# A change to a kernel

A Trainium2 kernel in raw Bass. Each change is traced through the code before it is run; then its result is given, and at the end why.

## The inputs

The reference program's inputs, by name, type and shape:

~~~text
x: float32 [64, 32, 512]
cond_128: float32 [64, 128]
fside_S_0: float32 [32]
L0_cond_W0: float32 [128, 128]
L0_cond_b0: float32 [128]
L0_cond_W1: float32 [128, 128]
L0_cond_b1: float32 [128]
L0_cond_W2: float32 [128, 8]
L0_cond_b2: float32 [8]
L0_cond_weight: float32 [8, 32, 32, 1]
L0_cond_bias_k: float32 [8, 32]
L0_ffn_W_gate: float16 [1792, 512]
L0_ffn_W_up: float16 [1792, 512]
L0_ffn_W_down: float16 [512, 1792]
L1_cond_weight: float32 [32, 8, 9]
L1_cond_c_weight: float32 [32, 128]
L1_ffn_W_base: float32 [512, 512]
L1_ffn_b_base: float32 [512]
L1_ffn_W_router: float32 [8, 512]
L1_ffn_A_stack: float32 [8, 16, 512]
L1_ffn_B_stack: float32 [8, 512, 16]
L2_cond_W0: float32 [128, 128]
L2_cond_b0: float32 [128]
L2_cond_W1: float32 [128, 128]
L2_cond_b1: float32 [128]
L2_cond_W2: float32 [128, 8]
L2_cond_b2: float32 [8]
L2_cond_weight: float32 [8, 32, 32, 1]
L2_cond_bias_k: float32 [8, 32]
L2_ffn_router_weight: float32 [64, 512]
L2_ffn_router_bias: float32 [64]
L2_ffn_expert_bias: float32 [64, 512]
L3_cond_W0: float32 [128, 128]
L3_cond_b0: float32 [128]
L3_cond_W1: float32 [128, 128]
L3_cond_b1: float32 [128]
L3_cond_W2: float32 [128, 8]
L3_cond_b2: float32 [8]
L3_cond_weight: float32 [8, 32, 32, 1]
L3_cond_bias_k: float32 [8, 32]
L3_ffn_weight: float32 [512, 512]
L3_ffn_bias: float32 [512]
L3_ffn_gate_w: float32 [8, 512]
L3_ffn_in_channel_scale: float32 [8, 512]
L3_ffn_out_channel_scale: float32 [8, 512]
~~~

## The kernel

This version passes the check below. Parts that the changes do not touch are left out, as marked.

~~~python
from contextlib import ExitStack
import concourse.bass as bass
from concourse import mybir
F32 = mybir.dt.float32
F32R = mybir.dt.float32r
ALU = mybir.AluOpType
ACT = mybir.ActivationFunctionType
AX = mybir.AxisListType.X
P = 128
D = 512
S = D // P
ROWS = 32
NB = 64
TB = P // ROWS
NT = NB // TB
GT = 4
G = NT // GT
GB = GT * TB
TOK = GT * P
K = 8
# ... lines 21 to 26 left out
E2 = 64
LOWEST = -3.0e38
E3 = 8
NPAD = 96
QUAD = 32
TAPS, PAD = 9, 4
# ... lines 33 to 37 left out
def build(nc, A, out):
    ctx = ExitStack()
    with ctx:
        def sb(name, shape, dt=F32):
            return ctx.enter_context(nc.sbuf_tensor(name, shape, dt))
        def sem(name):
            return ctx.enter_context(nc.semaphore(name))
        def views(t, *widths):
            at, out = 0, []
# ... lines 47 to 50 left out
        x_all = sb("x_all", [P, NT, D])
        xs = sb("xs", [P, GT, D])
        cT = sb("cT", [P, S, TOK])
        with ExitStack() as first:
            cS = [first.enter_context(nc.sbuf_tensor(f"cS{n}", [P, GT, D], F32)) for n in range(2)]
        c_hi = sb("c_hi", [P, S, TOK], F32R)
        c_lo = sb("c_lo", [P, S, TOK], F32R)
        with ExitStack() as first:
            def sb0(name, dt):
                return first.enter_context(nc.sbuf_tensor(name, [P, 2, TOK], dt))
# ... lines 61 to 63 left out
        agg = sb("agg", [P, 3, NT, ROWS])
# ... lines 65 to 83 left out
        wk, kbias, bmask, ident, cwT = views(pack_c, 3 * K * ROWS, 3 * ROWS, TB, P, ROWS)
# ... lines 85 to 94 left out
        stat = sb("stat", [P, 4, GT])
# ... lines 96 to 99 left out
        lg = sb("lg", [P, GT, E2])
# ... lines 101 to 104 left out
        with ExitStack() as first:
            def sb1(name, shape):
                return first.enter_context(nc.sbuf_tensor(name, shape, F32))
            war = sb1("war", [P, S, AR])
            wbase = sb1("wbase", [P, S, D])
            wlb = sb1("wlb", [P, D])
            bbase = sb1("bbase", [P, D])
            hm = sb1("hm", [P, GT, P])
# ... lines 113 to 119 stand in the diff
        lgT = lgT2[:, 0:P]
# ... lines 121 to 127 stand in the diff
        outc3 = sb("outc3", [P, D])
        rcat = sb("rcat", [P, GT, P])
        sgn = sb("sgn", [P, S, D], F32R)
# ... lines 131 to 136 stand in the diff
        bias_dram = nc.dram_tensor("bias_dram", (NB, 4, ROWS), F32).ap()
        ps = ctx.enter_context(nc.psum_tensor("ps", [P, 8, 512], F32))
        def bank(i):
            return ps[:, i, :]
# ... lines 141 to 143 left out
        blk_odd = prod[:].rearrange("p j k o -> p (j k o)")[:, 0:TOK].rearrange("p (j n) -> p j n", j=GT)
        bias_odd = prod[:].rearrange("p j k o -> p (j k o)")[:, TOK:2 * TOK]
        def bias_of(l, g):
            return bias_odd if l == 3 and g % 2 else bias_bc[:]
        def bias_ready(l, g):
            if l < 3:
                return s_bias_bc[l], 16 * (g + 1)
# ... lines 151 to 167 stand in the diff
        s_pack_b = sem("s_pack_b")
        s_pack_c = sem("s_pack_c")
# ... lines 170 to 179 left out
        s_weights23 = sem("s_weights23")
# ... lines 181 to 201 left out
        s_blk = [sem(f"s_blk{i}") for i in range(4)]
        s_cond_mm = [sem(f"s_cond_mm{i}") for i in range(4)]
        s_cT = [sem(f"s_cT{i}") for i in range(4)]
        s_product = [sem(f"s_product{i}") for i in range(4)]
        s_x_new = [sem(f"s_x_new{i}") for i in range(4)]
# ... lines 207 to 220 left out
        s_hmT = sem("s_hmT")
        s_base_bias = sem("s_base_bias")
# ... lines 223 to 228 left out
        s_share = sem("s_share")
        s_expert_rows = sem("s_expert_rows")
        s_wcat_turned = sem("s_wcat_turned")
        s_wT2 = sem("s_wT2")
        s_bias3_even = sem("s_bias3_even")
        s_bias3_odd = sem("s_bias3_odd")
# ... lines 235 to 248 stand in the diff
        s_logits3 = sem("s_logits3")
        s_shifted3 = sem("s_shifted3")
        s_exp3 = sem("s_exp3")
# ... lines 252 to 264 left out
        s_out = sem("s_out")
# ... lines 266 to 272 stand in the diff
        LOWS = (0, 2, 3, 1)
        def chunk_of(t, s):
# ... lines 275 to 296 stand in the diff
        STG = 16 * Q * DT
# ... lines 298 to 300 left out
        def _(sp):
# ... lines 302 to 306 left out
            sp.dma_start(xs[:], xd[:, 0:GT, :]).then_inc(s_staged[0], 16)
            def bias(l, g):
                if l == 3 and g == 0:
                    sp.wait_ge(s_cT[1], G * S)
# ... lines 311 to 313 left out
                elif l == 3:
                    sp.wait_ge(s_cT[3], (g - 1) * S)
                elif l > 0 or g > 0:
                    before, done = (l, g * S) if g else (l - 1, G * S)
                    sp.wait_ge(s_cT[before], done)
                src = bias_dram[g * GB:(g + 1) * GB, l, :].unsqueeze(0).broadcast_to([P, GB, ROWS])
                dst = bias_of(l, g).rearrange("p (b o) -> p b o", o=ROWS)
                sp.dma_start(dst, src).then_inc(bias_ready(l, g)[0], 16)
            def regroup(g):
                for r in range(2):
                    sp.wait_ge(s_y[r], 16 * 2 * (g + 1))
                if g:
                    sp.wait_ge(s_cond_mm[1], g * Q)
                for dt in range(DT):
                    at = 2 - (dt + 1) // 2
                    for q in range(Q):
                        src = y_dram[(dt + 1) % 2, g * GB:(g + 1) * GB, q * P // Q:(q + 1) * P // Q, :]
                        sp.dma_start(stg[dt * ROWS:(dt + 1) * ROWS, q, :, at:at + WIN],
                                     src.rearrange("b p c -> p b c")).then_inc(s_staged[1], 16)
            def put_back(g):
                for j in range(g * GT, (g + 1) * GT):
                    sp.wait_ge(s_parted, j + 1)
# ... lines 336 to 351 stand in the diff
            sp.dma_start(bias_dram, btab[:]).then_inc(s_bias_dram, 16)
            sp.wait_ge(s_bias_dram, 16)
            sp.wait_ge(s_slice[M - 1], 16)
            sp.dma_start(x_all[:], xd).then_inc(s_x, 16)
# ... lines 356 to 364 left out
            for g in range(1, G):
                bias(0, g)
                sp.wait_ge(s_cond_mm[0], g * S)
                sp.dma_start(xs[:], xd[:, g * GT:(g + 1) * GT, :]).then_inc(s_staged[0], 16)
# ... lines 369 to 374 left out
            for n in range(4):
                at, h, to = n * ROWS, n // 2, n % 2
# ... lines 377 to 415 left out
        def _(pool):
# ... lines 417 to 436 left out
            def block_diagonal(l, g):
# ... lines 438 to 444 left out
                dst = blk_of(l, g)
# ... lines 446 to 496 left out
            def base_bias(g):
                for j in range(g * GT, (g + 1) * GT):
                    pool.tensor_tensor(x_all[:, j, :], x_all[:, j, :], bbase[:], ALU.add).then_inc(s_base_bias, 1)
            pool.wait_ge(s_weights1, LOADS1)
            pool.wait_ge(s_parted, NT - GT)
# ... lines 502 to 505 left out
            pool.wait_ge(s_parted, NT)
            base_bias(G - 1)
            pool.wait_ge(s_weights23, LOADS23)
            pool.wait_ge(s_w_hi, 3)
            half = P // 2
            pool.wait_ge(s_base_bias, NT)
            for n, (w, src) in enumerate(((in_w, inc3), (out_w, outc3))):
# ... lines 513 to 515 left out
                pool.wait_ge(s_y[r], 16 * 2 * G)
# ... lines 517 to 533 stand in the diff
                    pool.wait_ge(s_scaled_hi, S * g + s + 1)
                    pool.tensor_tensor(lo[:, s], cT3(g)[:, s], hi[:, s].bitcast(F32), ALU.subtract).then_inc(s_scaled_lo_pool, 1)
            def bias_3(g):
                pool.wait_ge(s_cond_mm[3], S * (g + 1))
                pool.dma_start(x_all[:, g * GT:(g + 1) * GT, :], A["bias3"].unsqueeze(1).broadcast_to([P, GT, D]),
                               accum_op=ALU.add).then_inc(s_bias3[g], 16)
            def finish_3(g, js):
                pool.wait_ge(s_bias3[g], 16)
                for j in js:
                    pool.wait_ge(s_rescaled, g * GT + j + 1)
                    xg = x_all[:, g * GT + j, :]
                    pool.tensor_tensor(xg, xg, t1[:, j], ALU.add).then_inc(s_x_new[3], 1)
# ... lines 546 to 561 left out
        def _(pe):
            def mm(o, l, r, start=True, stop=True):
                return pe.matmul(o, l, r, start=start, stop=stop)
            def cols(j):
                return slice(j * P, (j + 1) * P)
# ... lines 567 to 570 left out
            for i in range(3):
                pe.wait_ge(s_gelu, i + 1)
                mm(bank(3 + i)[:, 0:NB], net_w1[:, i * HID:(i + 1) * HID], h1[:, i]).then_inc(s_mlp, 1)
            for i in range(3):
                pe.wait_ge(s_gelu, 3 + i + 1)
                mm(bank(6)[0:NB, i * K:(i + 1) * K], h2[:, i], net_w2[:, i * K:(i + 1) * K]).then_inc(s_mlp, 1)
# ... lines 577 to 580 left out
            mm(bank(3)[:, 0:NT * K], selrep, att_m[:, 0]).then_inc(s_att_spread, 1)
            pe.wait_ge(s_pack_c, 16)
            pe.transpose(bank(0)[:, 0:NB], att_m[:, 0], ident[0:NB, 0:NB]).then_inc(s_att_turned, 1)
            pe.wait_ge(s_att, 9)
            mm(bank(2)[:, 0:NT * K], strip2[:].rearrange("b c o -> b (c o)"), att_m[:, 1])
            mm(bank(2)[:, NT * K:2 * NT * K], selrep, att_m[:, 2]).then_inc(s_att_spread, 1)
            for i in (1, 2):
                ins = pe.transpose(bank(1)[:, (i - 1) * NB:i * NB], att_m[:, i], ident[0:NB, 0:NB])
            ins.then_inc(s_att_turned, 1)
            pe.wait_ge(s_terms, 1)
            mm(bank(0), ones[:], terms).then_inc(s_bias0, 1)
            def nothing():
                pass
            def cond_chunk(l, g, s, b):
                for j in range(GT):
# ... lines 596 to 604 stand in the diff
                for s, b in enumerate(banks):
                    before[s]()
                    cond_chunk(l, g, s, b)
            def gate_up(g, m):
# ... lines 609 to 618 left out
                if m == 0:
                    for s in range(S):
                        pe.wait_ge(s_c_hi, S * g + s + 1)
                        product(0, c_hi, s)
                        if s == 0:
                            pe.wait_ge(s_cT[0], S * g + 2)
# ... lines 625 to 669 left out
            for ready, js in ((s_blk_half, (0, 1)), (s_blk[0], (2, 3))):
                pe.wait_ge(ready, 1)
                for s in range(S):
                    for j in js:
                        ins = mm(bank(4 + s)[:, cols(j)], xs[:, j, cols(s)], blk[:, j])
                    if 3 in js:
                        ins.then_inc(s_cond_mm[0], 1)
# ... lines 677 to 687 left out
            def lora_a_router(g):
                pe.wait_ge(s_weights1, LOADS1)
                pe.wait_ge(s_cT[1], GT * g + GT)
                for j in range(GT):
                    for s in range(S):
                        ins = mm(bank(4 + j)[:, 0:AR], cT[:, s, cols(j)], war[:, s], s == 0, s == S - 1)
                ins.then_inc(s_lora_a, 1)
            def base(g, js, chunks=range(S)):
                for j in js:
                    for s in chunks:
                        mm(bank(j), cT[:, s, cols(j)], wbase[:, s], s == 0, False)
            def turn_hm(g, b):
# ... lines 700 to 708 stand in the diff
                pe.wait_ge(s_hm, g + 1)
# ... lines 710 to 713 left out
                conv(g + 1, Q - 1)
# ... lines 715 to 742 stand in the diff
                        ins = mm(bank(4)[h * E2:(h + 1) * E2, 0:2 * P], wr2[:, s, 0:E2], c[:, h], s == 0, s == S - 1)
                ins.then_inc(s_router2, 1)
            def turn_logits2(g):
                pe.wait_ge(s_lgT2, g + 1)
                for a in range(2):
                    ins = pe.transpose(bank(4)[:, (2 + a) * P:(3 + a) * P], lgT2[:, cols(a)], ident)
                ins.then_inc(s_logits2, 1)
# ... lines 750 to 829 stand in the diff
                    pe.wait_ge(s_osc, GT * g + j + 1)
                passes = [(part, s) for s in chunks for part in (hi, lo)]
                if j == 0:
                    passes = [(hi, s) for s in chunks] + [(lo, s) for s in LOWS]
                for part, s in passes:
                    if j == 0 and part is hi:
                        pe.wait_ge(s_scaled_hi, S * g + s + 1)
                    if j == 0 and part is lo:
                        pe.wait_ge(*low_written(g, s, s_scaled_lo_pool, s_scaled_lo_dve))
                    first, last = s == 0 and part is hi, s == (S - 1 if j else LOWS[-1]) and part is lo
                    ins = mm(bank(j), part[:, s, cols(j)], sgn[:, s], first, last)
                if last:
                    ins.then_inc(s_product[3], 1)
            def turn_routing(g):
                pe.wait_ge(s_rcat, g + 1)
                for j in range(GT):
                    ins = pe.transpose(routing_bank(g)[:, cols(j)], rcat[:, j], ident)
                ins.then_inc(s_rcat_turned, 1)
# ... lines 848 to 858 stand in the diff
                        pe.wait_ge(s_rescaled, GT * (g - 1) + j + 1)
                    mm(bank(j), wT[:, cols(j)], out_w[:]).then_inc(s_out_scale, 1)
            def cond3(g, second):
                free = [(lambda s=s: pe.wait_ge(s_scaled, S * (g - 1) + s + 1)) for s in POOL_LOWS]
                free += [(lambda s=s: pe.wait_ge(s_scaled_lo_dve, 2 * (g - 1) + s + 1)) for s in range(2)]
                cond(3, g, UPPER, [free[0], free[1], lambda: (second(), free[2]()), free[3]])
            lora_a_router(0)
            pe.wait_ge(s_x_new[0], G * GT)
# ... lines 867 to 869 left out
            for g in range(G - 1):
# ... lines 871 to 898 stand in the diff
                    sign_product(g, 1, (1, 2))
                    turn_logits3(g + 1)
# ... lines 901 to 911 stand in the diff
                else:
                    sign_product(g + 1, 0)
                    out_scales(g + 1, (3,))
            for j in range(1, GT - 1):
                sign_product(G - 1, j)
            pe.wait_ge(s_osc, NT)
            for h, n in enumerate(HALVES):
# ... lines 919 to 922 left out
                ins.then_inc(s_product[3], 1)
        @block.scalar
        def _(act):
            def copy(o, i):
                return act.activation(o, i, ACT.Copy)
# ... lines 928 to 931 left out
            for n, dst in enumerate((h1, h2)):
                for i in range(3):
                    at = 3 * n + i
# ... lines 935 to 952 left out
            def layer0(g, more):
                for m in range(M):
# ... lines 955 to 958 left out
                    copy(h_hi[:, m % 2], hff[:, m % 2]).then_inc(s_h_hi, 1)
# ... lines 960 to 963 left out
            copy(btab[:].rearrange("b l o -> b (l o)"), bank(1)[0:NB, 0:4 * ROWS]).then_inc(s_btab, 1)
            copy(biasN, bank(1)[:, P:P + NT]).then_inc(s_biasN, 1)
# ... lines 966 to 968 left out
            def exp(s_ready, s_done, g, width, to=ex):
                act.wait_ge(s_ready, g + 1)
                act.activation(to[:, :, 0:width], lg[:, :, 0:width], ACT.Exp).then_inc(s_done, 1)
            for g in range(G):
                exp(s_shifted1, s_exp1, g, E1)
                act.wait_ge(s_hm_turned, g + 1)
                copy(hmT[:], bank(4 if g < G - 1 else 3)).then_inc(s_hmT, 1)
                if g == 2:
                    act.wait_ge(s_weights23, LOADS23)
                    act.wait_ge(s_product[0], G * GT)
# ... lines 979 to 1037 stand in the diff
                act.wait_ge(s_rcat_turned, g + 1)
                copy(wT[:], routing_bank(g)).then_inc(s_wT3, 1)
                def high(n):
                    act.wait_ge(s_scaled, S * g + n + 1)
                    copy(halves(g)[0][:, n], chunk_of(cT3(g), n)).then_inc(s_scaled_hi, 1)
                def out_scale(j):
                    act.wait_ge(s_out_scale, GT * g + j + 1)
                    copy(osc[:, j], bank(j)).then_inc(s_osc, 1)
# ... lines 1046 to 1052 left out
                for n in range(1, S):
                    high(n)
# ... lines 1055 to 1061 stand in the diff
                return dve.tensor_tensor(o, a, b, op)
            dve.memset(scrap[:], 0.0).then_inc(s_set, 1)
# ... lines 1064 to 1067 left out
            tt(flat, bank(6)[0:NB, 0:3 * K], b2, ALU.add).then_inc(s_att, 1)
# ... lines 1069 to 1071 left out
            tt(att[:], att[:], st0[:, 0].unsqueeze(2).broadcast_to([NB, 3, K]), ALU.subtract).then_inc(s_att, 1)
            dve.wait_ge(s_aexp, 1)
            dve.tensor_reduce(st0[:, 0], att[:], AX, ALU.add).then_inc(s_att, 1)
# ... lines 1075 to 1077 left out
            tt(att[:], att[:], st0[:, 1].unsqueeze(2).broadcast_to([NB, 3, K]), ALU.mult).then_inc(s_att, 1)
# ... lines 1079 to 1088 left out
            for n in range(2):
                js = slice(n * GT // 2, (n + 1) * GT // 2)
# ... lines 1091 to 1105 left out
            def cond1(g):
# ... lines 1107 to 1111 left out
                def add(q):
# ... lines 1113 to 1123 left out
            def residual(l, g, js=range(GT)):
                for j in js:
                    dve.wait_ge(s_product[l], GT * g + j + 1)
                    xt = x_all[:, ds(g * GT + j, 1), :]
                    tt(xt, xt, bank(j).unsqueeze(1), ALU.add).then_inc(s_x_new[l], 1)
# ... lines 1129 to 1171 left out
            def route1(g):
# ... lines 1173 to 1177 left out
                tt(c, head, bc(stat[:, 0], E1), ALU.subtract).then_inc(s_shifted1, 1)
# ... lines 1179 to 1194 left out
                tt(hm[:].rearrange("p j (e r) -> p j e r", r=RANK), h,
                   c.unsqueeze(3).broadcast_to([P, GT, E1, RANK]), ALU.mult).then_inc(s_hm, 1)
            dve.memset(t8[:], -1.0).then_inc(s_set, 1)
            dve.wait_ge(s_set, 3)
            with dve.Fori(0, G - 1) as g:
                route1(g)
# ... lines 1201 to 1216 stand in the diff
                    ins = dve.max(m8[:, j], lt[:, j])
                link(ins, True)
                tt(lg[:], lt, bc(m8[:, :, 0], E2), ALU.subtract).then_inc(s_shifted2, 1)
                before_replace()
# ... lines 1221 to 1229 stand in the diff
                                                   accum_out=tsum[:, j:j + 1])
                ins.then_inc(s_wcat, 1)
# ... lines 1232 to 1244 stand in the diff
                for n, (s, b) in enumerate(chunks, first):
                    dve.wait_ge(s_cond_mm[3], S * g + n + 1)
# ... lines 1247 to 1266 stand in the diff
                link(tt(e, exps3, bc(stat[:, 2], E3), ALU.mult))
                r4 = rcat[:].rearrange("p j (q k) -> p j q k", q=4)
                for q in (0, 2):
                    ins = dve.tensor_copy(r4[:, :, q, 0:E3].bitcast(F32R), e)
                link(ins)
                link(tt(r4[:, :, 1, 0:E3], e, r4[:, :, 0, 0:E3], ALU.subtract))
                assert link.count[0] == PER3
                tt(r4[:, :, 3, 0:E3], e, r4[:, :, 0, 0:E3], ALU.subtract).then_inc(s_rcat, 1)
            def scale_in(g, chunks):
                for s in chunks:
                    dve.wait_ge(s_in_scale, S * g + s + 1)
                    tt(chunk_of(cT3(g), s), cT3(g)[:, s], bank(4 + s), ALU.mult).then_inc(s_scaled, 1)
            def split_x(g, s):
                hi, lo = halves(g)
                dve.wait_ge(s_scaled_hi, S * g + s + 1)
                tt(lo[:, s], chunk_of(cT3(g), s), hi[:, s].bitcast(F32), ALU.subtract).then_inc(s_scaled_lo_dve, 1)
            def scale_out(g, js):
                for j in js:
                    dve.wait_ge(s_product[3], GT * g + j + 1)
# ... lines 1286 to 1298 stand in the diff
                scale_in(g, range(S))
# ... lines 1300 to 1303 left out
                if g == 0:
                    cond3(1, SECOND3[2:], 2)
# ... lines 1306 to 1308 left out
            for h, n in enumerate(HALVES):
                dve.wait_ge(s_product[3], NT + h)
                last = bank(GT - 1 + h)[:, n]
                tt(last, osc[:, GT - 1, n], last, ALU.mult).then_inc(s_rescaled, 1)
                dve.wait_ge(s_bias3[G - 1], 16)
                dve.wait_ge(s_rescaled, NT + h)
                tt(x_all[:, NT - 1, n], x_all[:, NT - 1, n], last, ALU.add).then_inc(s_tail, 1)
def kernel(**inputs):
# ... lines 1317 to 1320 left out
    def cols(a):
        return a.reshape(*a.shape[:-1], P, S).swapaxes(-1, -2).reshape(a.shape)
# ... lines 1323 to 1344 left out
    for r in range(S):
        for tap in range(TAPS):
            at = r + tap - PAD + S
# ... lines 1348 to 1360 left out
    host = {
# ... lines 1362 to 1370 left out
        "eb2": np.tile(cols(v["L2_ffn_expert_bias"]), (2, 1)),
# ... lines 1372 to 1386 left out
~~~

## The check

Each version is built for the chip and then run in the instruction-level simulator with its race detector on. The run must end, and the outputs must be finite and agree with the reference within bounds. A version can fail by a data race, a semaphore race, a deadlock, NaN or inf, wrong values, a read of memory that it has not written, or a refusal by the build. The simulator fills memory that was never written with NaN and refuses most reads of bytes that still belong to an earlier tile. The race detector takes semaphore waits and drains, with what follows from them, as order. Queue order serves between TensorE's matmuls and transposes, except in the row-tile case below; on another engine it does not order a compute instruction's write after an earlier compute instruction's read, whatever the distance. It also counts as data races, when nothing orders them, two engines on one PSUM bank and 32-partition quadrant, reads included; two matmuls from different row tiles of one tiling mode into one bank and quadrant; and two Pool instructions in which different Q7 cores both read or both write the same 16 partitions, the cores being counted from each operand's start partition. A wait on an engine's compute instruction covers its earlier compute instructions. Most reads of SBUF or PSUM bytes last written under another tensor's name are refused, padding included.

## Change 1, to the kernel above

~~~diff
--- before.py
+++ after.py
@@ -113,7 +113,7 @@
             hmT = sb1("hmT", [P, TOK])
         t1 = sb("t1", [P, GT, D])
         osc = sb("osc", [P, GT, D])
-        wT2 = sb("wT2", [P, 2 * P])
+        wT2 = [sb("wT2", [P, 2 * P])]
         wT = sb("wT", [P, TOK], F32R)
         wcat = sb("wcat", [P, GT, E2])
         lgT2 = sb("lgT2", [P, 2 * P])
@@ -121,7 +121,7 @@
         wr2 = sb("wr2", [P, S, NPAD])
         wr3 = sb("wr3", [P, S, NPAD])
         small2 = sb("small2", [P, E2])
-        rbT, tsum, inverse3 = small2[:, 0:1], small2[:, GT:2 * GT], small2[:, 2 * GT:3 * GT]
+        rbT, tsum = small2[:, 0:1], small2[:, GT:2 * GT]
         eb2 = sb("eb2", [P, D])
         wsg = sb("wsg", [P, S, D])
         inc3 = sb("inc3", [P, D])
@@ -131,6 +131,9 @@
         in_w = sb("in_w", [P, D], F32R)
         out_w = sb("out_w", [P, D], F32R)
         cS += [sb(f"cS{n}", [P, GT, D]) for n in (2, 3)]
+        wT2 += [sb("wT2_odd", [P, 2 * P])]
+        share2 = sb("share2", [P, G, GT])
+        inverse2 = sb("inverse2", [P, G, GT])
         y_dram = nc.dram_tensor("y_dram", (2, NB, ROWS * S, WIN), F32).ap()
         w_dram = nc.dram_tensor("w_dram", (ROWS, S, CB * P), F32).ap()
         x_dram = nc.dram_tensor("x_dram", (NB * ROWS, D), F32).ap()
@@ -151,17 +154,21 @@
             return (s_bias3_odd if g % 2 else s_bias3_even), 16 * (g // 2 + 1)
         early_x = stg[:].rearrange("p q b n -> p (q b n)")
         def xT(g):
-            if g < 2:
-                return early_x[:, g * GT * D:(g + 1) * GT * D].rearrange("p (b n) -> p b n", b=TB)
-            return xs[:] if g == 2 else osc[:]
+            if g == 2:
+                return xs[:]
+            n = g % 3
+            return early_x[:, n * GT * D:(n + 1) * GT * D].rearrange("p (b n) -> p b n", b=TB)
         def blk_of(l, g):
             return blk_odd if l == 3 and g % 2 else blk
-        exps3, shares3 = [bank(4)[:, n * P:n * P + GT * E3].rearrange("p (j e) -> p j e", e=E3) for n in (2, 3)]
-        ex_last = bank(5)[:, 0:GT * E2].rearrange("p (j e) -> p j e", e=E2)
+        def router_bank(g):
+            return bank(4 if g else 6)
+        def of_routing3(g, n):
+            return router_bank(g)[:, n * P:n * P + GT * E3].rearrange("p (j e) -> p j e", e=E3)
+        ex_last = bank(7)[:, 0:GT * E2].rearrange("p (j e) -> p j e", e=E2)
         def ex_of(g):
             return ex_last if g == G - 1 else ex[:]
         def cT3(g):
-            return xs if g % 2 else cT
+            return cT if g % 2 else xs
         terms = silu[:, 0]
         prod0 = hff[:].rearrange("p b (j k o) -> p (b j) k o", k=K, o=ROWS)
         s_pack_a = sem("s_pack_a")
@@ -235,14 +242,17 @@
         s_masks2 = sem("s_masks2")
         s_biasN = sem("s_biasN")
         s_x_dram = [sem(f"s_x_dram{g}") for g in range(G)]
+        s_x_dram_last = sem("s_x_dram_last")
         s_xT = [sem(f"s_xT{g}") for g in range(G)]
         s_cS = sem("s_cS")
         s_c_turned = sem("s_c_turned")
         s_lgT2 = sem("s_lgT2")
         s_logits2 = sem("s_logits2")
-        s_cT_last = sem("s_cT_last")
         s_cS_scaled = sem("s_cS_scaled")
-        s_cS_added = [sem(f"s_cS_added{g}") for g in range(G)]
+        s_pool_scaled = sem("s_pool_scaled")
+        s_c_added = sem("s_c_added")
+        s_cS_added = sem("s_cS_added")
+        s_experts_added = sem("s_experts_added")
         s_rcat_zero = sem("s_rcat_zero")
         s_router3 = sem("s_router3")
         s_lgT3 = sem("s_lgT3")
@@ -266,7 +276,6 @@
         block = ctx.enter_context(nc.Block())
         COND = {0: 0, 2: 1, 3: 2}
         UPPER = [4, 5, 6, 7]
-        ORDER3 = (3, 0, 1, 2)
         MIXED2 = 4 * (G - 1) + 4 * G
         LOADS23 = 16 * 8
         POOL_LOWS, DVE_LOWS = (0, 1), (2, 3)
@@ -275,22 +284,16 @@
             return bank(4 + s) if s in DVE_LOWS else t[:, s]
         def low_written(g, s, by_pool, by_dve):
             return (by_dve, 2 * g + DVE_LOWS.index(s) + 1) if s in DVE_LOWS else (by_pool, 2 * g + s + 1)
-        def order2(g):
-            return tuple((max(g - 1, 0) + n) % GT for n in range(GT))
-        def base2(g):
-            return GT if g == 0 else 0
-        UPDATES2 = (3, 0, 1, 2)
-        def dve_places(g):
-            return GT if g < 2 else GT - 1
-        def stored(g):
-            return sum(dve_places(n) for n in range(g))
+        def rows_bank(g, j):
+            return bank(4 + j if g < 2 else (0, 5, 6, 7)[j])
+        def turned_bank(g, j):
+            return bank(j if g else 4 + j)
         def experts_bank(g, j):
-            return bank((5, 6, 7, 1 if g == G - 1 else g)[j])
-        def weights_bank(g):
-            return bank(7 if g == G - 1 else 4)
+            return bank((0, 5, 7, 1)[j] if g == G - 1 else j)
         def routing_bank(g):
-            return bank(5 if g else 0)
-        SECOND3 = ((3, 3), (0, 2), (1, 3), (2, 2))
+            return bank(5 if g else 6)
+        FIRST3 = (5, 6, 7, 5)
+        SECOND3 = ((3, 2), (0, 3), (1, 2), (2, 3))
         def cT2(g):
             return cS[G - 1] if g == 0 else cT
         HALVES = (slice(0, D // 2), slice(D // 2, D))
@@ -336,16 +339,22 @@
                     dst = y_dram[:, j * TB:(j + 1) * TB].rearrange("h b (c s) n -> (b c) h (s n)", s=S)
                     sp.dma_start(dst, halves_x[:, j % 2].rearrange("p h s c -> p h (s c)")).then_inc(s_y[j % 2], 16)
             def spill(g):
-                sp.wait_ge(s_x_new[1], GT * (g + 1))
-                dst = x_dram[g * TOK:(g + 1) * TOK].rearrange("(j p) n -> p j n", p=P)
-                sp.dma_start(dst, x_all[:, g * GT:(g + 1) * GT, :]).then_inc(s_x_dram[g], 16)
+                parts = ((0, GT, s_x_dram[g]),) if g < G - 1 else ((0, 2, s_x_dram[g]), (2, GT, s_x_dram_last))
+                for j0, j1, done in parts:
+                    sp.wait_ge(s_x_new[1], GT * g + j1)
+                    dst = x_dram[g * TOK + j0 * P:g * TOK + j1 * P].rearrange("(j p) n -> p j n", p=P)
+                    sp.dma_start(dst, x_all[:, g * GT + j0:g * GT + j1, :]).then_inc(done, 16)
             def fetch(g):
                 sp.wait_ge(s_x_dram[g], 16)
                 if g == 0:
                     sp.wait_ge(s_cond_mm[1], G * Q)
                 if g == 2:
                     sp.wait_ge(s_cond_mm[0], G * S)
+                if g == G - 1:
+                    sp.wait_ge(s_cond_mm[2], GT)
                 for j in range(GT):
+                    if g == G - 1 and j == 2:
+                        sp.wait_ge(s_x_dram_last, 16)
                     src = x_dram[(g * GT + j) * P:(g * GT + j + 1) * P].rearrange("(b i) n -> i b n", b=TB)
                     sp.dma_start(xT(g)[j * ROWS:(j + 1) * ROWS], src).then_inc(s_xT[g], 16)
             sp.wait_ge(s_btab, 2)
@@ -517,17 +526,32 @@
             block_diagonal(3, 1)
             pool.wait_ge(s_hmT, G)
             pool.memset(rcat[:], 0.0).then_inc(s_rcat_zero, 1)
+            def add_rows(g):
+                pool.wait_ge(s_x_new[1], G * GT)
+                pool.wait_ge(s_share, g + 1)
+                pool.wait_ge(s_c_turned, GT * (g + 1))
+                for j in (2, 3):
+                    pool.tensor_scalar(cS[g][:, j], cS[g][:, j], share2[:, g, j:j + 1], None,
+                                       ALU.mult).then_inc(s_pool_scaled, 1)
+                for j in (2, 3, 0, 1):
+                    if j < 2:
+                        pool.wait_ge(s_cS_scaled, 2 * g + j + 1)
+                        pool.wait_ge(s_x_new[2], GT * g + j + 1)
+                    else:
+                        pool.wait_ge(s_pool_scaled, 2 * g + j - 1)
+                    xg = x_all[:, g * GT + j, :]
+                    pool.tensor_tensor(xg, xg, cS[g][:, j], ALU.add).then_inc(s_c_added, 1)
             def add_scaled(g):
-                pool.wait_ge(s_x_new[2], GT * (g + 1))
-                pool.wait_ge(s_cS_scaled, GT * (g + 1))
-                pool.dma_start(x_all[:, g * GT:(g + 1) * GT, :], cS[g][:], accum_op=ALU.add).then_inc(s_cS_added[g], 16)
+                pool.wait_ge(s_experts_added, GT)
+                pool.wait_ge(s_cS_scaled, 2 * g + GT)
+                pool.dma_start(x_all[:, g * GT:(g + 1) * GT, :], cS[g][:], accum_op=ALU.add).then_inc(s_cS_added, 16)
             for g in range(G - 1):
-                add_scaled(g)
+                add_rows(g)
             def add_experts(js):
                 for j in js:
                     pool.wait_ge(s_expert_rows, j + 1)
                     xg = x_all[:, NT - GT + j, :]
-                    pool.tensor_tensor(xg, xg, t1[:, j], ALU.add).then_inc(s_x_new[2], 1)
+                    pool.tensor_tensor(xg, xg, t1[:, j], ALU.add).then_inc(s_experts_added, 1)
             def split_x(g):
                 hi, lo = halves(g)
                 for s in POOL_LOWS:
@@ -596,9 +620,14 @@
                     x = x_all[:, g * GT + j, cols(s)] if l == 3 else xs[:, j, cols(s)]
                     ins = mm(bank(b)[:, cols(j)], x, blk_of(l, g)[:, j])
                 ins.then_inc(s_cond_mm[l], 1)
+            def x_ready(g):
+                pe.wait_ge(s_x_new[2], GT * (g + 1))
+                pe.wait_ge(s_c_added, GT * (g + 1))
             def cond(l, g, banks, before):
-                if l == 3:
-                    pe.wait_ge(s_cS_added[g], 16)
+                if l == 3 and g == G - 1:
+                    pe.wait_ge(s_cS_added, 16)
+                elif l == 3:
+                    x_ready(g)
                 else:
                     pe.wait_ge(s_staged[l], 16 * (g + 1))
                 pe.wait_ge(s_blk[l], g + 1)
@@ -700,9 +729,9 @@
                 for j in range(GT):
                     ins = pe.transpose(bank(b)[:, cols(j)], hm[:, j], ident)
                 ins.then_inc(s_hm_turned, 1)
-            def lora_b(g):
+            def lora_b(g, js=range(GT)):
                 pe.wait_ge(s_hmT, g + 1)
-                for j in range(GT):
+                for j in js:
                     mm(bank(j), hmT[:, cols(j)], wlb[:], False, True).then_inc(s_product[1], 1)
             def layer1(g):
                 base(g, range(GT))
@@ -715,28 +744,31 @@
                 lora_b(g)
                 lora_a_router(g + 1)
                 pe.wait_ge(s_x_new[1], GT * (g + 1))
-            def mix_rows(g, places):
-                for n in places:
-                    j = order2(g)[n]
+            def mix_rows(g):
+                pe.wait_ge(s_xT[g], 16 * GT)
+                if g == 1:
+                    pe.wait_ge(s_cT[2], GT)
+                if g > 1:
+                    pe.wait_ge(s_cT[2], GT * (g - 1) + 1)
+                for j in range(GT):
                     at = slice(j * ROWS, (j + 1) * ROWS)
+                    for b in range(TB):
+                        ins = mm(rows_bank(g, j)[b * ROWS:(b + 1) * ROWS], agg[at, 1, g * GT + b], xT(g)[at, b])
+                    ins.then_inc(s_cond_mm[2], 1)
+            def turn_c(g, js=range(GT)):
+                for j in js:
+                    pe.wait_ge(s_cS, GT * g + j + 1)
                     if g == 1:
                         pe.wait_ge(s_x_new[1], GT * (G - 1) + j + 1)
-                    if g >= 2 and n == GT - 1:
-                        pe.wait_ge(s_x_new[2], GT * (g - 2) + 1)
-                    for b in range(TB):
-                        ins = mm(bank(base2(g) + j)[b * ROWS:(b + 1) * ROWS], agg[at, 1, g * GT + b], xT(g)[at, b])
-                    ins.then_inc(s_cond_mm[2], 1)
-            def turn_c(g, places=range(GT)):
-                for n in places:
-                    j = order2(g)[n]
-                    pe.wait_ge(s_cS, GT * g + n + 1)
+                    if g > 1 and j < 2:
+                        pe.wait_ge(s_x_new[2], GT * (g - 2) + j + 1)
                     for s in range(S):
-                        ins = pe.transpose(bank(base2(g) + j)[:, cols(s)], cS[g][:, j, cols(s)], ident)
+                        ins = pe.transpose(turned_bank(g, j)[:, cols(s)], cS[g][:, j, cols(s)], ident)
                     ins.then_inc(s_c_turned, 1)
             def router2(g):
-                pe.wait_ge(s_cT[2], stored(g + 1))
-                if g >= 2:
-                    pe.wait_ge(s_cT_last, g - 1)
+                pe.wait_ge(s_cT[2], GT * (g + 1))
+                if g == 0:
+                    pe.wait_ge(s_cS, GT + 1)
                 for s in range(S):
                     c = cT2(g)[:, s].rearrange("p (a h n) -> p h a n", a=2, h=2)
                     for h in range(2):
@@ -750,80 +782,80 @@
             def turn_weights(g):
                 pe.wait_ge(s_wcat, g + 1)
                 for a in range(2):
-                    ins = pe.transpose(weights_bank(g)[:, cols(a)], wcat[:, 2 * a:2 * a + 2].rearrange("p j e -> p (j e)"),
-                                       ident)
+                    ins = pe.transpose(bank(4)[:, cols(a)], wcat[:, 2 * a:2 * a + 2].rearrange("p j e -> p (j e)"), ident)
                 ins.then_inc(s_wcat_turned, 1)
             def experts2(g, a):
                 pe.wait_ge(s_wT2, g + 1)
                 for h in range(2):
                     e = slice(h * E2, (h + 1) * E2)
-                    mm(experts_bank(g, 2 * a + h), wT2[e, cols(a)], eb2[e]).then_inc(s_product[2], 1)
+                    mm(experts_bank(g, 2 * a + h), wT2[g % 2][e, cols(a)], eb2[e]).then_inc(s_product[2], 1)
             def last1(g):
-                base(g, (0, 1))
+                base(g, (0,))
+                base(g, (1,), (0,))
                 pe.wait_ge(s_hm, g + 1)
                 turn_hm(g, 3)
-                pe.wait_ge(s_xT[0], 16 * GT)
                 pe.wait_ge(s_pool_step, MIXED2)
-                mix_rows(0, range(GT))
+                mix_rows(0)
+                base(g, (1,), (1, 2, 3))
+                turn_c(0)
+                lora_b(g, (0, 1))
                 base(g, (2,))
-                turn_c(0)
-                pe.wait_ge(s_hmT, g + 1)
-                base(g, (3,), (0, 1))
-                pe.wait_ge(s_weights23, LOADS23)
-                router2(0)
-                base(g, (3,), (2,))
-                turn_logits2(0)
-                base(g, (3,), (3,))
-                lora_b(g)
-                turn_weights(0)
-                pe.wait_ge(s_xT[1], 16 * GT)
-                mix_rows(1, (0, 1))
-                experts2(0, 0)
-                mix_rows(1, (2, 3))
-                turn_c(1)
+                mix_rows(1)
+                lora_b(g, (2,))
+                base(g, (3,))
+                lora_b(g, (3,))
             def layer2(g):
+                if g == 0:
+                    pe.wait_ge(s_weights23, LOADS23)
+                router2(g)
+                turn_c(g + 1, (0,))
+                turn_logits2(g)
+                turn_c(g + 1, (1, 2, 3))
+                if g + 2 < G:
+                    mix_rows(g + 2)
+                else:
+                    x_ready(0)
+                    pe.wait_ge(s_blk[3], 1)
+                    for s in (0, 1):
+                        cond_chunk(3, 0, s, FIRST3[s])
+                turn_weights(g)
+                pe.wait_ge(s_cT[2], GT * (g + 2))
                 if g:
-                    turn_c(g + 1, (0, 1, 2))
-                    turn_weights(g)
-                    turn_c(g + 1, (3,))
-                    experts2(g, 0)
-                pe.wait_ge(s_cT[2], stored(g + 1) + 1)
-                experts2(g, 1)
-                router2(g + 1)
+                    experts2(g - 1, 1)
                 if g + 2 < G:
-                    pe.wait_ge(s_xT[g + 2], 16 * GT)
-                    mix_rows(g + 2, range(GT))
-                turn_logits2(g + 1)
+                    pe.wait_ge(s_cS, GT * (g + 2) + 1)
+                experts2(g, 0)
             def last2(g):
-                pe.wait_ge(s_cS_added[0], 16)
-                pe.wait_ge(s_blk[3], 1)
-                for s in ORDER3:
-                    if s == ORDER3[-1]:
-                        pe.wait_ge(s_x_new[2], GT * g)
-                    cond_chunk(3, 0, s, s)
-                pe.wait_ge(s_cS_added[1], 16)
-                pe.wait_ge(s_blk[3], 2)
+                router2(g)
+                cond_chunk(3, 0, 2, FIRST3[2])
+                turn_logits2(g)
                 pe.wait_ge(s_cT[3], 1)
-                second_chunk(0)
+                cond_chunk(3, 0, 3, FIRST3[3])
+                pe.wait_ge(s_x_new[2], GT * (g - 1))
+                experts2(g - 1, 1)
                 router3(0)
                 turn_weights(g)
                 turn_logits3(0)
                 pe.wait_ge(s_share, G)
+                pe.wait_ge(s_x_new[2], GT * (g - 1) + 2)
                 experts2(g, 0)
                 experts2(g, 1)
             def second_chunk(n):
                 s, b = SECOND3[n]
+                pe.wait_ge(s_x_new[2], GT * (G - 2) + 3 + n % 2)
+                if n >= 2:
+                    pe.wait_ge(s_cT[3], S + n - 1)
                 cond_chunk(3, 1, s, b)
             def router3(g):
                 pe.wait_ge(s_cT[3], S * (g + 1))
                 for s in range(S):
                     for j in range(GT):
-                        ins = mm(bank(4)[j * QUAD:(j + 1) * QUAD, 0:P], wr3[:, s, 0:QUAD], cT3(g)[:, s, cols(j)],
+                        ins = mm(router_bank(g)[j * QUAD:(j + 1) * QUAD, 0:P], wr3[:, s, 0:QUAD], cT3(g)[:, s, cols(j)],
                                  s == 0, s == S - 1)
                 ins.then_inc(s_router3, 1)
             def turn_logits3(g):
                 pe.wait_ge(s_lgT3, g + 1)
-                pe.transpose(bank(4)[:, P:2 * P], lgT, ident).then_inc(s_logits3, 1)
+                pe.transpose(router_bank(g)[:, P:2 * P], lgT, ident).then_inc(s_logits3, 1)
             def sign_product(g, j, chunks=range(S)):
                 hi, lo = halves(g)
                 if chunks[0] == 0:
@@ -848,11 +880,13 @@
             def in_scales(g):
                 pe.wait_ge(s_wT3, g + 1)
                 for s in range(S):
+                    if g == 0 and s in (1, 3):
+                        pe.wait_ge(s_expert_rows, 2 if s == 1 else 3)
                     mm(bank(4 + s), in_w[:, cols(s)], wT[:]).then_inc(s_in_scale, 1)
             def out_scales(g, js=range(GT)):
                 for j in js:
-                    if g == 0 and j == 1:
-                        pe.wait_ge(s_expert_rows, GT)
+                    if g == 0 and j < 2:
+                        pe.wait_ge(s_expert_rows, 1 if j == 0 else GT)
                     if g == 0 and j > 1:
                         pe.wait_ge(s_cT[3], 2 * S)
                     if g:
@@ -871,28 +905,28 @@
                 layer2(g)
             last2(G - 1)
             turn_routing(0)
+            x_ready(1)
+            pe.wait_ge(s_blk[3], 2)
+            second_chunk(0)
             second_chunk(1)
             pe.wait_ge(s_w_hi, 3)
             pe.wait_ge(s_w_lo, 2)
             pe.wait_ge(s_wT3, 1)
             out_scales(0, (0,))
-            pe.wait_ge(s_expert_rows, GT - 1)
             in_scales(0)
-            pe.wait_ge(s_cT[3], S + 1)
             second_chunk(2)
-            pe.wait_ge(s_cT[3], S + 2)
             second_chunk(3)
             out_scales(0, (1,))
             for g in range(G - 1):
                 sign_product(g, 0)
                 if g == 0:
-                    sign_product(0, 1, (0, 1, 2))
+                    sign_product(0, 1, (0, 1))
+                    router3(1)
                     out_scales(0, (2, 3))
-                    router3(1)
-                    sign_product(0, 1, (3,))
-                    sign_product(0, 2, (0,))
+                    sign_product(0, 1, (2, 3))
                     turn_logits3(1)
-                    sign_product(0, 2, (1, 2, 3))
+                    sign_product(0, 2)
+                    sign_product(0, 3, (0,))
                 else:
                     sign_product(g, 1, (0,))
                     router3(g + 1)
@@ -901,11 +935,11 @@
                     sign_product(g, 1, (3,))
                     sign_product(g, 2)
                 turn_routing(g + 1)
-                sign_product(g, 3, (0, 1))
+                sign_product(g, 3, (1, 2) if g == 0 else (0, 1))
                 in_scales(g + 1)
                 if g + 2 == G:
                     out_scales(g + 1, (0,))
-                sign_product(g, 3, (2, 3))
+                sign_product(g, 3, (3,) if g == 0 else (2, 3))
                 out_scales(g + 1, (0, 1, 2) if g + 2 < G else (1, 2))
                 if g + 2 < G:
                     cond3(g + 2, lambda: out_scales(g + 1, (3,)))
@@ -979,59 +1013,58 @@
                     for dst, src in ((in_w, inc3), (out_w, outc3)):
                         copy(dst[:], src[:]).then_inc(s_w_hi, 1)
                     act.activation(sgn[:], wsg[:], ACT.Sign).then_inc(s_w_hi, 1)
-            def rows_out(g, places):
-                for n in places:
-                    j = order2(g)[n]
-                    act.wait_ge(s_cond_mm[2], GT * g + n + 1)
-                    act.activation(cS[g][:, j], bank(base2(g) + j), ACT.Identity,
+            def rows_out(g, js=range(GT)):
+                for j in js:
+                    act.wait_ge(s_cond_mm[2], GT * g + j + 1)
+                    act.activation(cS[g][:, j], rows_bank(g, j), ACT.Identity,
                                    bias=biasN[:, g * GT + j:g * GT + j + 1]).then_inc(s_cS, 1)
-            def store_last(g):
-                j = order2(g)[GT - 1]
-                act.wait_ge(s_c_turned, GT * (g + 1))
-                copy(cT2(g)[:, :, j * P:(j + 1) * P],
-                     bank(base2(g) + j).rearrange("p (s n) -> p s n", s=S)).then_inc(s_cT_last, 1)
-            def scale_rows(g):
+            def store_c(g, js=range(GT)):
+                for j in js:
+                    act.wait_ge(s_c_turned, GT * g + j + 1)
+                    copy(cT2(g)[:, :, j * P:(j + 1) * P],
+                         turned_bank(g, j).rearrange("p (s n) -> p s n", s=S)).then_inc(s_cT[2], 1)
+            def scale_rows(g, js):
                 act.wait_ge(s_share, g + 1)
                 act.wait_ge(s_c_turned, GT * (g + 1))
-                for j in range(GT):
-                    act.activation(cS[g][:, j], cS[g][:, j], ACT.Copy, scale=stat[:, 3, j:j + 1]).then_inc(s_cS_scaled, 1)
+                for j in js:
+                    act.activation(cS[g][:, j], cS[g][:, j], ACT.Copy, scale=share2[:, g, j:j + 1]).then_inc(s_cS_scaled, 1)
             def logits_out(g):
                 act.wait_ge(s_router2, g + 1)
                 act.activation(lgT2[:], bank(4)[:, 0:2 * P], ACT.Identity, bias=rbT).then_inc(s_lgT2, 1)
             def weights_out(g):
                 act.wait_ge(s_wcat_turned, g + 1)
-                copy(wT2[:], weights_bank(g)[:, 0:2 * P]).then_inc(s_wT2, 1)
+                copy(wT2[g % 2][:], bank(4)[:, 0:2 * P]).then_inc(s_wT2, 1)
             def layer2(g):
                 logits_out(g)
-                if 0 < g < G - 1:
-                    rows_out(g + 1, (0, 1))
+                store_c(g + 1, (0, 1))
                 exp(s_shifted2, s_exp2, g, E2)
-                if 0 < g < G - 1:
-                    rows_out(g + 1, (2, 3))
+                store_c(g + 1, (2, 3))
+                if g + 2 < G:
+                    rows_out(g + 2, (0,))
                 weights_out(g)
-                if g == 0:
-                    rows_out(1, range(GT))
-                elif g + 1 < G:
-                    store_last(g + 1)
-                scale_rows(g)
+                if g + 2 < G:
+                    rows_out(g + 2, (1, 2, 3))
+                scale_rows(g, (0, 1))
             act.wait_ge(s_biasN, 1)
-            rows_out(0, range(GT))
+            rows_out(0)
+            store_c(0)
+            rows_out(1)
             for g in range(G - 1):
                 layer2(g)
             def expert_rows(js):
                 for j in js:
                     act.wait_ge(s_product[2], NT - GT + j + 1)
                     act.activation(t1[:, j], experts_bank(G - 1, j), ACT.Copy,
-                                   scale=inverse3[:, j:j + 1]).then_inc(s_expert_rows, 1)
+                                   scale=inverse2[:, G - 1, j:j + 1]).then_inc(s_expert_rows, 1)
             logits_out(G - 1)
             exp(s_shifted2, s_exp2, G - 1, E2, ex_last)
             for g in range(G):
                 act.wait_ge(s_router3, g + 1)
-                copy(lgT, bank(4)[:, 0:P]).then_inc(s_lgT3, 1)
+                copy(lgT, router_bank(g)[:, 0:P]).then_inc(s_lgT3, 1)
                 if g == 0:
                     weights_out(G - 1)
                 act.wait_ge(s_shifted3, g + 1)
-                act.activation(exps3, lg[:, :, 0:E3], ACT.Exp).then_inc(s_exp3, 1)
+                act.activation(of_routing3(g, 2), lg[:, :, 0:E3], ACT.Exp).then_inc(s_exp3, 1)
                 if g == 0:
                     act.wait_ge(s_share, G)
                     expert_rows((0, 1))
@@ -1055,7 +1088,7 @@
                 for j in range(0 if 0 < g < G - 1 else 1, GT):
                     out_scale(j)
                     if g == 0 and j == 1:
-                        scale_rows(G - 1)
+                        scale_rows(G - 1, range(GT))
         @block.vector
         def _(dve):
             def tt(o, a, b, op):
@@ -1201,16 +1234,12 @@
                 cond1(g + 1)
                 dve.wait_ge(s_base_bias, GT * (g + 1))
                 residual(1, g)
-            def store_c(g):
-                for n, j in enumerate(order2(g)[:dve_places(g)]):
-                    dve.wait_ge(s_c_turned, GT * g + n + 1)
-                    dve.tensor_copy(cT2(g)[:, :, j * P:(j + 1) * P],
-                                    bank(base2(g) + j).rearrange("p (s n) -> p s n", s=S)).then_inc(s_cT[2], 1)
             route1(G - 1)
-            store_c(0)
-            def route2(g, before_replace=lambda: None, before_weights=lambda: None):
+            dve.wait_ge(s_base_bias, NT)
+            residual(1, G - 1)
+            def route2(g, before_replace=lambda: None):
                 link, ex = linker(before2, PER2, g), ex_of(g)
-                inverse = inverse3 if g == G - 1 else stat[:, 2]
+                inverse = inverse2[:, g]
                 lt = bank(4)[:, 2 * P:4 * P].rearrange("p (j e) -> p j e", j=GT)
                 dve.wait_ge(s_logits2, g + 1)
                 for j in range(GT):
@@ -1221,9 +1250,8 @@
                 for j in range(GT):
                     ins = dve.match_replace(rest[:, j], m8[:, j], lt[:, j], LOWEST)
                 link(ins)
-                before_weights()
                 if g:
-                    dve.wait_ge(s_cS_scaled, GT * g)
+                    dve.wait_ge(s_wcat_turned, g)
                 dve.wait_ge(s_exp2, g + 1)
                 for j in range(GT):
                     ins = dve.scalar_tensor_tensor(wcat[:, j], rest[:, j], LOWEST, ex[:, j], ALU.is_equal, ALU.mult,
@@ -1232,13 +1260,15 @@
                 link(dve.tensor_reduce(stat[:, 1], ex, AX, ALU.add))
                 link(dve.reciprocal(inverse, stat[:, 1]))
                 dve.wait_ge(s_wcat, g + 1)
-                tt(stat[:, 3], tsum, inverse, ALU.mult).then_inc(s_share, 1)
+                tt(share2[:, g], tsum, inverse, ALU.mult).then_inc(s_share, 1)
                 assert link.count[0] == PER2
-            def final2(g):
-                for j in UPDATES2:
+            def final2(g, js):
+                for j in js:
                     dve.wait_ge(s_product[2], GT * g + j + 1)
+                    if j >= 2:
+                        dve.wait_ge(s_c_added, GT * g + j - 1)
                     xt = x_all[:, g * GT + j, :]
-                    dve.scalar_tensor_tensor(xt, experts_bank(g, j), stat[:, 2, j:j + 1], xt, ALU.mult,
+                    dve.scalar_tensor_tensor(xt, experts_bank(g, j), inverse2[:, g, j:j + 1], xt, ALU.mult,
                                              ALU.add).then_inc(s_x_new[2], 1)
             def cond3(g, chunks, first=0):
                 dve.wait_ge(*bias_ready(3, g))
@@ -1247,20 +1277,23 @@
                     tt(cT3(g)[:, s], bank(b), bias_of(3, g), ALU.add).then_inc(s_cT[3], 1)
             for g in range(G - 1):
                 route2(g)
-                if g == 0:
-                    dve.wait_ge(s_base_bias, NT)
-                    residual(1, G - 1)
-                store_c(g + 1)
-                final2(g)
-            route2(G - 1, lambda: cond3(0, [(s, s) for s in ORDER3[:1]]), lambda: cond3(0, [(s, s) for s in ORDER3[1:]], 1))
+                if g + 2 == G:
+                    cond3(0, [(s, FIRST3[s]) for s in (0, 1)])
+                if g:
+                    final2(g - 1, (2, 3))
+                final2(g, (0, 1))
+            cond3(0, [(2, FIRST3[2])], 2)
+            route2(G - 1, lambda: cond3(0, [(3, FIRST3[3])], 3))
             dve.wait_ge(s_rcat_zero, 1)
             def route3(g):
                 link = linker(before3, PER3, g)
                 dve.wait_ge(s_logits3, g + 1)
-                lt = bank(4)[:, P:2 * P].rearrange("p (j e) -> p j e", j=GT)[:, :, 0:E3]
-                e = shares3
+                lt = router_bank(g)[:, P:2 * P].rearrange("p (j e) -> p j e", j=GT)[:, :, 0:E3]
+                e, exps3 = of_routing3(g, 3), of_routing3(g, 2)
                 link(dve.tensor_reduce(stat[:, 0], lt, AX, ALU.max))
                 tt(lg[:, :, 0:E3], lt, bc(stat[:, 0], E3), ALU.subtract).then_inc(s_shifted3, 1)
+                if g == 0:
+                    final2(G - 2, (2,))
                 dve.wait_ge(s_exp3, g + 1)
                 link(dve.tensor_reduce(stat[:, 1], exps3, AX, ALU.add))
                 link(dve.reciprocal(stat[:, 2], stat[:, 1]))
@@ -1286,13 +1319,14 @@
                     if g:
                         dve.wait_ge(s_x_new[3], GT * (g - 1) + j + 1)
                     else:
-                        dve.wait_ge(s_x_new[2], NT - GT + j + 1)
+                        dve.wait_ge(s_experts_added, j + 1)
                     tt(t1[:, j], osc[:, j], bank(j), ALU.mult).then_inc(s_rescaled, 1)
             for g in range(G):
                 if g:
                     scale_out(g - 1, range(1))
                 route3(g)
                 if g == 0:
+                    final2(G - 2, (3,))
                     cond3(1, SECOND3[:2])
                 if g:
                     scale_out(g - 1, range(1, GT - 1))
~~~

### Trace

1. Hunks in order.
- wT2 becomes a pair of buffers. inverse3 leaves small2, and share2 and inverse2 are added, per group.
- xT(3) moves from osc to early_x part 0. The layer-3 routing of group 0 moves to bank 6, ex_last to bank 7, and cT3 swaps xs and cT.
- Semaphores added: s_x_dram_last, s_pool_scaled, s_c_added, s_experts_added. s_cS_added becomes a single one. s_cT_last is gone.
- Bank maps: rows_bank, turned_bank, experts_bank, routing_bank, FIRST3, SECOND3.
- SP: spill(3) is in two parts, and fetch(3) waits on s_cond_mm[2].
- Pool: add_rows replaces the accumulating DMA for groups 0 to 2.
- PE: last1, layer2, last2 and the tail are reordered.
- ACT takes over all of store_c and, for groups 0 to 2, scales only rows 0 and 1.
- DVE: residual(1,3) moves up, and final2 is split.

2. Constants: NT=16, GT=4, G=4, S=4. Does fetch(3) overwrite live data? xT(3) has n=0, which is xT(0)'s place. `pe` finishes mix_rows(0) at s_cond_mm[2]=4, and fetch(3) waits for GT=4. The rows of x_dram for j=0,1 are covered by s_x_dram[3], and those for j=2,3 by s_x_dram_last before the third DMA. s_xT[3] still reaches 64.

3. PE last1. mix_rows(0) fills banks 4 to 7 after s_hm>=4, so route1(3) has read its logits there. turn_c(0) rewrites each bank after s_cS>=j+1. mix_rows(1) waits s_cT[2]>=4, so ACT has read the four turned banks. turn_hm uses bank 3, and base of j=3 follows lora_b's s_hmT>=4. Base of bank 1 starts with s=0 and continues after other banks are used, so its flags hold.

4. Could mix_rows(1), now before lora_b of j=2,3, deadlock with spill(3)? Its second part waits s_x_new[1]>=16, which needs s_xT[1] from fetch(1). The order of the SP calls is left out, so no cycle is visible. On ACT, rows_out(0), store_c(0), rows_out(1) follow the hmT copies, and the PE work that they need waits on ACT only for ACT's earlier calls.

5. PE layer2(0). router2(0) writes bank 4 after s_cS>=5 (row bank 4 read). turn_c(1,j) writes banks 0 to 3 after s_x_new[1]>=13+j. mix_rows(2) writes 0,5,6,7. Bank 0 needs s_cT[2]>=5, which is waited, and banks 5 to 7 need s_cS>=8, which turn_c(1,3) waited. experts2(0,0) uses banks 0,1 after s_cT[2]>=8 and s_cS>=9. In mix_rows each row tile j has its own bank, so no two row tiles share one.

6. layer2(1). turn_c(2,0) waits s_x_new[2]>=1 and turn_c(2,1) waits 2. DVE order gives (0;0,1)=1,2, then (0;2,3)=3,4, (1;0,1)=5,6, (1;2,3)=7,8, (2;0,1)=9,10. Banks 2,3 are free by s_cT[2]>=8. mix_rows(3) waits s_cT[2]>=9, and s_cS>=12 was waited. experts2(0,1) writes banks 2,3 after s_cT[2]>=12, and its product counts 3,4 match final2. experts2(1,0) waits s_cS>=13.

7. layer2(2). turn_c(3,0) waits 5, which also covers final2(0;2,3) on banks 2,3. x_ready(0) needs s_c_added>=4. Pool's order 2,3,0,1 needs s_cS_scaled>=2 and s_x_new[2]>=2, both already reached. Chunks go to banks 5,6, whose rows were read (s_cS=16). experts2(1,1) follows s_cT[2]>=16.

8. Is wT2 overwritten while wanted? weights_out(2) rewrites half 0 after turn_weights(2), which is behind experts2(0,1) in layer2(1). weights_out(3) rewrites half 1 after turn_weights(3), behind experts2(1,1). A TensorE increment covers earlier matmuls, because they complete in program order according to the Trainium skill's TensorE page.

9. last2. Bank 7 takes chunk 2. DVE reads it before route2(3), and ACT writes ex_last only after s_shifted2=4, so that read is covered. Bank 5 takes chunk 3 after s_cT[3]>=1. experts2(2,1) waits 8, so banks 2,3 have been read. router3(0) on bank 6 waits s_cT[3]>=4. experts2(3,*) uses 0,5,7,1: s_x_new[2]>=10 frees 0 and 1, s_share=4 ends the reads of bank 7, and s_cT[3]=4 frees 5.

10. Does removing the wait on s_cS_scaled in route2 expose tsum or wcat? wcat is guarded by s_wcat_turned>=g. tsum is read by the share op of g-1, while the write in g follows `link(...)` on later DVE instructions. The printed linker calls appear to be waits on the engine's own chain, which cover earlier ops. The share and inverse values that others read late are per group, so they are never rewritten.

11. Pool against DVE on x_all. For j>=2 Pool adds first, and final2 waits GT*g+j-1, which is 1 and 2 for g=0. For j<2 DVE goes first and Pool waits GT*g+j+1. Spill's read is over, since s_c_turned depends on the fetched data. Pool's tensor_scalar has SBUF operands only and a [P,1] scalar. Its result is waited for by s_pool_scaled>=2g+j-1. The 16-partition shares match.

12. cS[0] and cS[1] lie in memory freed before c_hi and c_lo. Could high(0) overwrite rows not yet added? It follows s_scaled, hence in_scales(0), which is behind x_ready(1) with s_c_added>=8. That closes it. The body of halves is left out.

13. Swap of cT3: cond3(0) writes xs after s_cond_mm[3]>=1, behind mix_rows(2), the last reader of xT(2). cond3(1) writes cT behind router2(3). cT for store_c(1) is free because turn_c(1) follows base. cS[3] as cT2(0) is rewritten only after mix_rows(3), behind router2(0).

14. Tail. second_chunk(0) needs 11 (final2(2,2) inside route3(0)), and second_chunk(1) needs 12. DVE gives both without more PE work. Chunks 2,3 wait s_cT[3]>=5,6. out_scales(0,0) waits s_expert_rows>=1; in_scales waits 2 for bank 5 and 3 for bank 7; j=1 waits 4 for bank 1. Bank 6 is free after s_wT3.

15. router3(1) now precedes out_scales(0,(2,3)), and both need s_cT[3]>=8. DVE reaches that after scale_in, which needs PE's in_scales(0), issued before, and the splits, which need ACT's high. ACT then finishes out_scale(2),(3) before the second lgT copy, and PE issues those scales before turn_logits3(1). No cycle. Partial products of j=3, chunks (0,),(1,2),(3,), cover each s once.

16. End counts: s_cS_scaled reaches 6+4=10, and add_scaled(3) waits 2*3+4=10. s_experts_added reaches 4. scale_out(0) waits j+1 on it before rewriting t1. cond(3,3) waits 16 on the single s_cS_added. Space grows by about 1 KiB plus small tiles, and no total can be formed.

17. Forecast: no fault is found. The riskiest new access is the split update of x_all by Pool and DVE, closed by `dve.wait_ge(s_c_added, GT * g + j - 1)` and `pool.wait_ge(s_x_new[2], GT * g + j + 1)`. What remains is the unseen SP call order and halves. A pass is expected.

Verdict before the run: it passes the check (chance of passing: 77 in 100).

### Result

The version passed the check. It also gave the right result on a Trainium2 chip.

## Why change 1 passed

A near version failed with a semaphore race:

~~~text
SemaphoreRace: PE (I-2001) waits for semaphore $169 s_x_new2 >= 12, which can be met by Pool (I-577) (incremented it to 12) and also by Pool (I-577) (incremented it to 12), Pool (I-579) (incremented it to 14): on hardware the wait may pass after either.
~~~

From that version to this one:

~~~diff
--- before.py
+++ after.py
@@ -253,4 +253,5 @@
         s_c_added = sem("s_c_added")
         s_cS_added = sem("s_cS_added")
+        s_experts_added = sem("s_experts_added")
         s_rcat_zero = sem("s_rcat_zero")
         s_router3 = sem("s_router3")
@@ -542,5 +543,5 @@
                     pool.tensor_tensor(xg, xg, cS[g][:, j], ALU.add).then_inc(s_c_added, 1)
             def add_scaled(g):
-                pool.wait_ge(s_x_new[2], GT * (g + 1))
+                pool.wait_ge(s_experts_added, GT)
                 pool.wait_ge(s_cS_scaled, 2 * g + GT)
                 pool.dma_start(x_all[:, g * GT:(g + 1) * GT, :], cS[g][:], accum_op=ALU.add).then_inc(s_cS_added, 16)
@@ -551,5 +552,5 @@
                     pool.wait_ge(s_expert_rows, j + 1)
                     xg = x_all[:, NT - GT + j, :]
-                    pool.tensor_tensor(xg, xg, t1[:, j], ALU.add).then_inc(s_x_new[2], 1)
+                    pool.tensor_tensor(xg, xg, t1[:, j], ALU.add).then_inc(s_experts_added, 1)
             def split_x(g):
                 hi, lo = halves(g)
@@ -1319,5 +1320,5 @@
                         dve.wait_ge(s_x_new[3], GT * (g - 1) + j + 1)
                     else:
-                        dve.wait_ge(s_x_new[2], NT - GT + j + 1)
+                        dve.wait_ge(s_experts_added, j + 1)
                     tt(t1[:, j], osc[:, j], bank(j), ALU.mult).then_inc(s_rescaled, 1)
             for g in range(G):
~~~

The place most easily broken is the count in `s_x_new[2]`. This change moves DVE's last two layer-2 updates, `final2(G - 2, (2,))` and `final2(G - 2, (3,))`, into and behind `route3(0)`. They give 11 and 12. Over the same stretch Pool runs `add_experts`, released by `s_expert_rows`, with no printed line ordering it against those two updates.

In the near version `add_experts` also incremented `s_x_new[2]`. The message shows a PE wait for 12 that Pool's own increments could meet. Two printed waits ask for 12: `second_chunk`'s `pe.wait_ge(s_x_new[2], GT * (G - 2) + 3 + n % 2)` with odd n, since 8 + 3 + 1 = 12, and `x_ready(2)`'s `pe.wait_ge(s_x_new[2], GT * (g + 1))`; the message does not say which of them it means. The wait in `second_chunk` protects bank 3, which `final2(2, (3,))` reads before the PE overwrites it. A Pool increment says nothing about that read.

Here `add_experts` ends in `.then_inc(s_experts_added, 1)`. Among the printed lines only DVE's `final2` now increments `s_x_new[2]`, in one fixed sequence up to 12, so 11 and 12 each name one update. The two consumers of Pool's sums moved as well: `pool.wait_ge(s_experts_added, GT)` and `dve.wait_ge(s_experts_added, j + 1)`.

The deciding rule is the one behind the message: an increment that a `>=` wait does not count, but by which it can also be met, must be ordered after the wait or after the increments that the wait counts. Harm to a chip from the near version was not run.

The trace in hindsight. The forecast was right. Steps 6 and 14 decided it: they count `s_x_new[2]` from DVE alone, 1 to 10 and then 11 and 12. Step 16 counts `s_experts_added` apart, to 4. No step says why Pool's sums must stay off `s_x_new[2]`, and step 17 names the `x_all` updates as the riskiest place instead.



Step 10 rests on a guess about `linker`; steps 4, 12 and 15 touch left-out lines (SP call order, `halves`, DVE lines after `scale_in`). The pass settles these doubts for the simulator, and the chip gave the right result in its run.

To carry over. When updates that share a counting semaphore are moved later on one engine, check whether another engine increments the same semaphore in that stretch. If nothing orders the two, a threshold in that stretch that leaves some of their increments uncounted no longer names one event.
